# A change to a kernel

A Trainium2 kernel in raw Bass. Each change is traced through the code before it is run; then its result is given, and at the end why.

## The inputs

From the reference program:

~~~python
kernel_name = 'mk_gnn_ffn_d2_gnn_r32_12fd2e'
~~~

The reference program's inputs, by name, type and shape:

~~~text
x: float32 [3125, 256]
src: int32 [50000]
dst: int32 [50000]
L0_gnn_W1: float32 [256, 256]
L0_gnn_b1: float32 [256]
L0_gnn_W2: float32 [256, 256]
L0_gnn_b2: float32 [256]
L0_ffn_W_fx: float32 [256, 512]
L0_ffn_b_fx: float32 [512]
L0_ffn_W_x: float32 [256, 512]
L0_ffn_b_x: float32 [512]
L0_ffn_W_slice: float32 [64, 64]
L0_ffn_b_slice: float32 [64]
L0_ffn_W_q: float32 [64, 64]
L0_ffn_W_k: float32 [64, 64]
L0_ffn_W_v: float32 [64, 64]
L0_ffn_W_out: float32 [512, 256]
L0_ffn_b_out: float32 [256]
L0_ffn_temperature: float32 [1, 8, 1, 1]
L1_gnn_Wq: float32 [256, 256]
L1_gnn_bq: float32 [256]
L1_gnn_Wk: float32 [256, 256]
L1_gnn_bk: float32 [256]
L1_gnn_Wv: float32 [256, 256]
L1_gnn_bv: float32 [256]
L1_gnn_Wp: float32 [256, 256]
L1_gnn_bp: float32 [256]
L1_gnn_ln_g: float32 [256]
L1_gnn_ln_b: float32 [256]
L1_gnn_W1: float32 [1024, 256]
L1_gnn_b1: float32 [1024]
L1_gnn_W2: float32 [256, 1024]
L1_gnn_b2: float32 [256]
L1_ffn_router_w: float32 [32, 256]
L1_ffn_router_b: float32 [32]
L1_ffn_W1: float32 [32, 256, 64]
L1_ffn_b1: float32 [32, 64]
L1_ffn_W2: float32 [32, 64, 256]
L1_ffn_b2: float32 [32, 256]
~~~

## The kernel

This version passes the check below. Parts that the changes do not touch are left out, as marked.

~~~python
from contextlib import ExitStack
import numpy as np
import concourse.bass as bass
from concourse import mybir
F32 = mybir.dt.float32
BF16 = mybir.dt.bfloat16
I32 = mybir.dt.int32
U32 = mybir.dt.uint32
ALU = mybir.AluOpType
ACT = mybir.ActivationFunctionType
AX = mybir.AxisListType.X
P = 128
NODES = 3125
EDGES = 50000
C = 256
KC = C // P
TILES = -(-NODES // P)
ROWS = TILES * P
# ... lines 19 to 26 left out
ADD_LAG = 8
SPREAD_LAG = 2
PAD_DST = ROWS
U = 4
SUMW = C + 1
H0, D0, G0 = 8, 64, 64
INNER = H0 * D0
H1, D1 = 8, 32
ACCW = C + H1
MLP = 4 * C
MC = MLP // P
EXPERTS, HID = 32, C // 4
EC = EXPERTS * HID // P
EPS = 1e-5
def early(t, n):
    return isinstance(t, int) and t < n
def late(t, count, n):
    return isinstance(t, int) and t >= count - n
def pipeline(eng, count, unroll, stages, begin=None):
# ... lines 46 to 54 left out
    last = count // unroll
# ... lines 56 to 62 left out
def landed(t, slot, unroll):
    return (t - slot) * (16 // unroll) + 16
class Chain:
    def __init__(self, eng, sem, start, length):
        self.eng, self.sem, self.start, self.length, self.n = eng, sem, start, length, 0
    def __call__(self, ins):
        ins.then_inc(self.sem, 1)
# ... lines 70 to 72 left out
def chain(eng, sem, length, at=0):
    return lambda t: Chain(eng, sem, length * t + at, length)
WEIGHTS = ["l0_w1t", "l0_w2t", "l0_fx", "l0_slice_out", "l1_qt", "l1_kvt", "l1_pt", "l1_w1t", "l1_w2t",
           "router_t", "moe_w1", "moe_b1", "moe_w2", "moe_b2", "w_slice", "w_q", "w_k", "w_v", "b_fx_row",
           "l1_b1", "ln_g", "ln_b"]
# ... lines 78 to 85 stand in the diff
            return nc.dram_tensor(name, shape, F32, kind="Internal").ap()
        step_src_dram = dram("step_sources", (STEP_TABLE, P))
        kv_dram = dram("kv_rows", (ROWS, 2 * C))
        sums_dram = [dram(f"first_end_sums{u}", (ROWS + P, SUMW)) for u in range(U)]
        wt_dram = dram("slice_weights_t", (TILES, P, INNER))
# ... lines 91 to 97 stand in the diff
            eng.wait_ge(signal, value)
            carry_waits(eng)
        bank = [ctx.enter_context(nc.psum_tensor(f"bank{i}", [P, 512], F32)) for i in range(8)]
        x = sb("x", [P, TILES, C])
        acc = sb("acc", [P, TILES * ACCW])
        q_tab = sb("q_tab", [P, TILES * C])
        ident = sb("ident", [P, P])
        iota_row = sb("iota_row", [P, P])
        ones = sb("ones", [P, P])
# ... lines 107 to 113 left out
        bias = {name: sb("b_" + name, [P, a[name].shape[1]]) for name in BIASES}
        slice_out = sb("slice_out", [P, INNER // P, C])
        b1_mlp = sb("b1_mlp", [P, MC])
        w_logits = sb("w_logits", [P, KC, INNER])
        b_logits = sb("b_logits", [P, INNER])
        moe_mask = sb("moe_mask", [EXPERTS, EXPERTS * HID], BF16)
        countdown = sb("countdown", [P, EXPERTS])
# ... lines 121 to 125 left out
        def normalize_stages(i):
            stats_ready, rstd_ready, pool_chain = norm_sems[i]
            base = norms_before[i]
            norms_before[i] += TILES
            def pool_stage(pool):
                def body(t, u):
                    rs = rstd[:, i, u % 2:u % 2 + 1]
                    fence(pool, stats_ready, base + t + 1)
                    pool.tensor_scalar(rs, mean_var[:, i, u % 2, 1:2], EPS, None, ALU.add).then_inc(pool_chain, 1)
                    pool.wait_ge(pool_chain, base + t + 1)
# ... lines 136 to 142 left out
            def apply(dve, row, out, t, u, out_ready):
                dve.wait_ge(stats_ready, base + t + 1)
                dve.wait_ge(rstd_ready, base + t + 1)
# ... lines 146 to 157 left out
        with ExitStack() as scope:
            def sc(name, shape, dt=F32):
                return scope.enter_context(nc.sbuf_tensor(name, shape, dt))
# ... lines 161 to 165 left out
            tile_end, tile_no = sc("tile_end", [P, TILES - 1]), sc("tile_no", [P, TILES - 1])
# ... lines 167 to 176 left out
            def _(sp):
# ... lines 178 to 181 left out
                for name in BIASES:
                    sp.dma_start(bias[name][:], a[name].broadcast_to((P, a[name].shape[1]))).then_inc(s_w, 16)
# ... lines 184 to 261 left out
        s_xn, s_xt, s_xtc = sem("a_xn_ready"), sem("a_xn_transposed"), sem("a_xnt_copied")
        s_mm, s_added = sem("a_product_ready"), sem("a_added")
        s_nchain, s_addchain = sem("a_norm_chain"), sem("a_add_chain")
        s_kept, s_zeroed = sem("a_xn_kept"), sem("a_mean_tables_zeroed")
        with ExitStack() as scope:
            def sc(name, shape, dt=F32):
                return scope.enter_context(nc.sbuf_tensor(name, shape, dt))
# ... lines 269 to 278 left out
            def _(sp):
                sp.dma_start(w_xt[:], a["w_xt"]).then_inc(s_wx, 16)
                sp.dma_start(b_x[:], a["b_x"]).then_inc(s_wx, 16)
                for table in sums_dram:
                    sp.dma_start(table.rearrange("(t p) w -> p t w", p=P),
                                 q_tab[:, 0:SUMW].unsqueeze(1).broadcast_to((P, TILES + 1, SUMW))).then_inc(s_zeroed, 16)
                sp.wait_ge(s_zeroed, 16 * U)
            @block.gpsimd
            def _(pool):
                pipeline(pool, TILES, 2, [(0, pool_norm(pool))])
# ... lines 289 to 309 left out
                link(dve.tensor_tensor(bias["b1"][:], bias["b1"][:], bias["b2"][:], ALU.add))
                dve.wait_ge(s_fold, 2 * KC + 2)
                def row_of(t):
                    return x[:, bass.ds(t, 1), :].rearrange("p a c -> p (a c)")
# ... lines 314 to 318 left out
                def add(t, u):
                    dve.wait_ge(s_mm, t + 1)
                    row = x[:, bass.ds(t, 1), :].rearrange("p a c -> p (a c)")
                    link = Chain(dve, s_addchain, t, 1)
                    link(dve.tensor_tensor(row, row, bank[6 + u][:, 0:C], ALU.add))
                    dve.tensor_tensor(row, row, bias["b1"][:], ALU.add).then_inc(s_added, 1)
# ... lines 325 to 328 left out
            def _(act):
                def copy(t, u):
                    act.wait_ge(s_xt, t + 1)
                    if not early(t, 2):
                        act.wait_ge(s_mm, t - 1)
                    act.copy(xnt[:, u, :], bank[4 + u][:, 0:C]).then_inc(s_xtc, 1)
                def keep(t, u):
                    act.wait_ge(s_xn, t + 1)
                    act.copy(acc[:, bass.ds(t * ACCW, C)], xn[:, u, :]).then_inc(s_kept, 1)
                pipeline(act, TILES, 2, [(1, keep), (1, copy)])
                act.wait_ge(s_kept, TILES)
# ... lines 340 to 353 left out
                def turn_rows(t, u):
                    pe.wait_ge(s_xn, t + 1)
                    if not early(t, 2):
                        pe.wait_ge(s_xtc, t - 1)
                    for k in range(KC):
                        mm = pe.transpose(bank[4 + u][:, k * P:(k + 1) * P], xn[:, u, k * P:(k + 1) * P], ident[:])
                    mm.then_inc(s_xt, 1)
# ... lines 361 to 370 left out
        G = STEP_UNROLL
# ... lines 372 to 376 left out
        s_add = [sem(f"m_rows_added{u}") for u in range(U)]
        with ExitStack() as scope:
            def sc(name, shape, dt=F32):
                return scope.enter_context(nc.sbuf_tensor(name, shape, dt))
# ... lines 381 to 419 left out
                def add(s, u):
                    if not early(s, U):
                        pool.wait_ge(s_add[u % U], landed(s, u % U, U) - 16)
                    pool.wait_ge(s_target, s + 1)
                    fence(pool, s_total, s + 1)
                    pool.indirect_dma_start(out=sums_dram[u % U], in_=total[:, u % U, :], in_offset=None,
                                            out_offset=bass.IndirectOffsetOnAxis(ap=target[:, u:u + 1], axis=0),
                                            compute_op=ALU.add).then_inc(s_add[u % U], 16)
# ... lines 428 to 486 left out
        s_xn, s_xt, s_xtc = sem("b_xn_ready"), sem("b_xn_transposed"), sem("b_xnt_copied")
        s_log, s_shift, s_exp, s_wgt = sem("b_logits_ready"), sem("b_shifted"), sem("b_exp_ready"), sem("b_weights_ready")
        s_wsum, s_u, s_wt, s_wtc = sem("b_weights_summed"), sem("b_sliced"), sem("b_weights_transposed"), sem("b_wt_copied")
        s_c0, s_c1, s_c2, s_c3 = sem("b_mean_chain"), sem("b_norm_chain"), sem("b_shift_chain"), sem("b_weigh_chain")
        s_init, s_added = sem("b_zeroed"), sem("b_added")
        s_store = [sem(f"b_wt_stored{u}") for u in range(2)]
        s_load = [sem(f"b_sums_landed{u}") for u in range(2)]
        wsum = sb("wsum", [P, INNER])
        with ExitStack() as scope:
            def sc(name, shape, dt=F32):
                return scope.enter_context(nc.sbuf_tensor(name, shape, dt))
# ... lines 498 to 509 left out
                def load(t, u):
                    if not early(t, 2):
                        sp.wait_ge(s_mean, t - 1)
                    for i, table in enumerate(sums_dram):
                        sp.dma_start(sums[:, u % 2, i, :], table.rearrange("(t p) w -> p t w", p=P)[:, bass.ds(t, 1), :]
                                     ).then_inc(s_load[u % 2], 16)
                def store(t, u):
                    sp.wait_ge(s_wtc, t + 1)
                    sp.dma_start(wt_rows[:, bass.ds(t, 1), :], wt[:, u % 2:u % 2 + 1, :]).then_inc(s_store[u % 2], 16)
# ... lines 519 to 546 left out
                def row_of(t):
                    return x[:, bass.ds(t, 1), :].rearrange("p a c -> p (a c)")
# ... lines 549 to 644 left out
            def sc(name, shape, dt=F32):
                return scope.enter_context(nc.sbuf_tensor(name, shape, dt))
# ... lines 647 to 673 left out
                def link(ins):
                    ins.then_inc(s_cv, 1)
                    count[0] += 1
                    dve.wait_ge(s_cv, count[0])
# ... lines 678 to 715 left out
            def _(act):
                act.wait_ge(s_cv, C_SUB)
                act.activation(prob[:], prob[:], ACT.Exp).then_inc(s_ca, 1)
# ... lines 719 to 761 left out
            def _(sp):
                sp.wait_ge(s_cv, C_LAST)
                pairs = attended.rearrange("p (m two) c -> p two m c", two=2)
                for half in range(2):
                    sp.dma_start(slice_out[half * G0:(half + 1) * G0, :, :], pairs[:, half, :, :]).then_inc(s_pack, 16)
                sp.wait_ge(s_pack, 32)
        pool_norm, measure, apply = normalize_stages(0)
        s_o, s_xn, s_xt, s_xtc = sem("d_slices_ready"), sem("d_xn_ready"), sem("d_xn_transposed"), sem("d_xnt_copied")
        s_qkv, s_q, s_kv = sem("d_products_ready"), sem("d_queries_kept"), sem("d_kv_ready")
        s_c1, s_zero, s_added = sem("d_norm_chain"), sem("d_acc_zeroed"), sem("d_added")
        s_load = [sem(f"d_wt_landed{u}") for u in range(2)]
        s_store = [sem(f"d_kv_stored{u}") for u in range(2)]
        with ExitStack() as scope:
            def sc(name, shape, dt=F32):
                return scope.enter_context(nc.sbuf_tensor(name, shape, dt))
# ... lines 777 to 781 left out
            def _(sp):
                def load(t, u):
                    if not early(t, 2):
                        sp.wait_ge(s_o, t - 1)
                    sp.dma_start(wt[:, u:u + 1, :], wt_rows[:, bass.ds(t, 1), :]).then_inc(s_load[u], 16)
                pipeline(sp, TILES, 2, [(0, load)])
            @block.gpsimd
            def _(pool):
                pool.memset(acc[:], 0.0).then_inc(s_zero, 1)
                pipeline(pool, TILES, 2, [(1, pool_norm(pool))])
                pool.wait_ge(s_zero, 1)
            @block.vector
            def _(dve):
                def keep(t, u):
                    dve.wait_ge(s_qkv, t + 1)
                    dve.tensor_tensor(q_tab[:, bass.ds(t * C, C)], bank[4 + u][:, 0:C], bias["bq"][:], ALU.add
                                      ).then_inc(s_q, 1)
                    if not early(t, 2):
                        dve.wait_ge(s_store[u], landed(t, u, 2) - 16)
                    dve.tensor_tensor(kv[:, u, :], bank[6 + u][:], bias["bkv"][:], ALU.add).then_inc(s_kv, 1)
                def row_of(t):
                    return x[:, bass.ds(t, 1), :].rearrange("p a c -> p (a c)")
# ... lines 804 to 823 left out
                def store(t, u):
                    act.wait_ge(s_kv, t + 1)
                    act.dma_start(kv_rows[:, bass.ds(t, 1), :], kv[:, u:u + 1, :]).then_inc(s_store[u], 16)
# ... lines 827 to 858 left out
        s_idx, s_oh, s_oht, s_ohc = sem("e_index_ready"), sem("e_onehot_ready"), sem("e_onehot_transposed"), sem("e_oht_copied")
        s_qe, s_prod, s_clip, s_exp = sem("e_queries_spread"), sem("e_product_ready"), sem("e_scores_clipped"), sem("e_exp_ready")
        s_msg, s_sum, s_acc, s_c = sem("e_message_ready"), sem("e_sum_ready"), sem("e_accumulated"), sem("e_scores_ready")
        Q = SLOTS // 2
        G = STEP_UNROLL
        PAIRS, PG = STEPS_RUN // 2, G // 2
        s_land = [sem(f"e_kv_landed{u}") for u in range(Q)]
        with ExitStack() as scope:
            def sc(name, shape, dt=F32):
                return scope.enter_context(nc.sbuf_tensor(name, shape, dt))
# ... lines 869 to 892 left out
            def _(act):
# ... lines 894 to 898 left out
                def copy_onehot_t(q, u):
# ... lines 900 to 902 left out
                    act.copy(onehot_t[:, u % 2, :], bank[u % 2][:, 0:2 * P]).then_inc(s_ohc, 1)
                def fetch_index(q, u):
                    u %= Q
                    if not early(q, Q):
                        fence(act, s_land[u], pair_landed(q, u) - 32)
                    act.copy(index[:, u, :], src_step[:, bass.ds(2 * q, 2)]).then_inc(s_idx, 1)
                pipeline(act, PAIRS, PG, [(0, fetch_index), (2, exponent), (0, copy_onehot_t)])
            @block.vector
            def _(dve):
                heads = "p i (h d) -> p i h d"
                offsets = [None] * G
                def load_offsets(i, v):
                    if v == 0:
                        offsets[:] = nc.values_load_multi_w_load_instructions(
                            acc_off[0:1, bass.ds(2 * i, G)], engines=(mybir.EngineType.DVE,), min_val=0,
                            max_val=(TILES - 1) * ACCW)[1]
                def make_onehot(q, u):
                    if not early(q, Q):
                        dve.wait_ge(s_sum, 2 * (q - (Q - 1)))
                    dve.tensor_tensor(onehot[:, u % Q, :, :], iota_row[:].unsqueeze(1).broadcast_to((P, 2, P)),
                                      dst_step[:, bass.ds(2 * q, 2)].unsqueeze(2).broadcast_to((P, 2, P)),
                                      ALU.is_equal).then_inc(s_oh, 1)
                def product(q, u):
                    dve.wait_ge(s_qe, q + 1)
                    dve.wait_ge(s_land[u % Q], pair_landed(q, u % Q))
                    if not early(q, 1):
                        dve.wait_ge(s_c, q)
                    dve.scalar_tensor_tensor(out=prod, in0=bank[2 + u % 2][:].rearrange("p (i c) -> p i c", i=2),
                                             scalar=float(D1) ** -0.5, in1=kv[:, u % Q, :, 0:C],
                                             op0=ALU.mult, op1=ALU.mult).then_inc(s_prod, 1)
                def scores(q, u):
                    dve.wait_ge(s_prod, q + 1)
                    dve.tensor_reduce(score[:, u % 2, :, :], prod.rearrange(heads, h=H1), AX, ALU.add).then_inc(s_c, 1)
# ... lines 936 to 945 left out
                def accumulate(q, u):
                    for i in range(2):
# ... lines 948 to 950 left out
                        row = acc[:, bass.ds(offsets[(2 * u + i + ADD_LAG) % G], ACCW)]
                        dve.tensor_tensor(row, row, bank[4 + 2 * (u % 2) + i][:, 0:ACCW], ALU.add).then_inc(s_acc, 1)
# ... lines 953 to 956 left out
            def _(pe):
                offsets = [None] * G
                def load_offsets(i, v):
                    offsets[2 * v:2 * v + 2] = nc.values_load_multi_w_load_instructions(
                        q_off[0:1, bass.ds(2 * i, 2)], engines=(mybir.EngineType.PE,), min_val=0,
                        max_val=(TILES - 1) * C)[1]
# ... lines 963 to 969 left out
                def spread_queries(q, u):
# ... lines 971 to 973 left out
                    for i in range(2):
                        mm = pe.matmul(bank[2 + u % 2][:, i * C:(i + 1) * C], onehot_t[:, u % 2, i * P:(i + 1) * P],
                                       q_tab[:, bass.ds(offsets[(2 * u + i + SPREAD_LAG) % G], C)], start=True, stop=True)
                    mm.then_inc(s_qe, 1)
                def sum_messages(q, u):
                    pe.wait_ge(s_msg, q + 1)
                    for i in range(2):
                        if not early(q, 2):
                            pe.wait_ge(s_acc, 2 * (q - 2) + i + 1)
                        pe.matmul(bank[4 + 2 * (u % 2) + i][:, 0:ACCW], onehot[:, u % Q, i, :], msg[:, u % 2, i, :],
# ... lines 984 to 989 stand in the diff
        s_wv, s_wvt, s_wvtc, s_y = sem("f_attended_ready"), sem("f_attended_transposed"), sem("f_attended_t_copied"), sem("f_y_ready")
# ... lines 991 to 1002 stand in the diff
            inv_den = sc("f_inv_den", [P, H1])
            wv, wvt, feat = (sc("f_" + n, [P, 2, C]) for n in ("wv", "wvt", "feat"))
            y = sc("f_y", [P, C])
# ... lines 1006 to 1029 stand in the diff
            @block.vector
            def _(dve):
                heads = "p (h d) -> p h d"
                def row_of(t):
                    return x[:, bass.ds(t, 1), :].rearrange("p a c -> p (a c)")
                def attended(t, u):
# ... lines 1036 to 1040 left out
                    dve.tensor_tensor(wv[:, u, :].rearrange(heads, h=H1),
                                      acc[:, bass.ds(t * ACCW, C)].rearrange(heads, h=H1),
                                      inv_den[:].unsqueeze(2).broadcast_to((P, H1, D1)), ALU.mult).then_inc(s_wv, 1)
                    measure1(dve, Chain(dve, s_n0, t, 1), row_of(t), t, u)
                    apply1(dve, row_of(t), feat[:, u, :], t, u, s_feat)
                def y_and_norm(t, u):
# ... lines 1047 to 1056 left out
                def down_and_norm(t, u):
                    dve.wait_ge(s_down, t + 1)
                    link = Chain(dve, s_c3, 2 * t, 2)
                    link(dve.tensor_tensor(row_of(t), row_of(t), bank[3][:, 0:C], ALU.add))
                    link(dve.tensor_tensor(row_of(t), row_of(t), bias["b2m"][:], ALU.add))
# ... lines 1062 to 1112 stand in the diff
                    if not early(t, 2):
                        act.wait_ge(s_down, t - 1)
                    for m in range(MC):
                        ins = act.activation(hidden[:, u, m, :], bank[4 + m // 4][:, (m % 4) * P:(m % 4 + 1) * P], ACT.Gelu,
                                             bias=b1_mlp[:, m:m + 1])
                    ins.then_inc(s_gelu, 1)
                def copy_hnt(t, u):
                    act.wait_ge(s_hnt, t + 1)
                    if not early(t, 2):
                        act.wait_ge(s_hid, t - 1)
                    act.copy(hnt[:, u, :], bank[0][:, 0:C]).then_inc(s_hntc, 1)
                def copy_wvt(t, u):
                    act.wait_ge(s_wvt, t + 1)
# ... lines 1126 to 1175 stand in the diff
                                       start=(m == 0), stop=(m == MC - 1))
                    mm.then_inc(s_down, 1)
                def turn_xn(t, u):
                    pe.wait_ge(s_xn, t + 1)
                    pe.wait_ge(s_hntc, TILES if late(t, TILES, 3) else t + 3)
                    if late(t, TILES, 2):
                        pe.wait_ge(s_xntc, t)
                    turn(t, xn[:, u, :], bank[0][:, 0:C], s_xnt)
                def up(t, u):
# ... lines 1185 to 1192 left out
                    mm.then_inc(s_hid, 1)
                def attention_out(t, u):
                    pe.wait_ge(s_wvtc, TILES if late(t, TILES, 2) else t + 2)
# ... lines 1196 to 1201 left out
                def turn_hn(t, u):
# ... lines 1203 to 1205 left out
                    elif not early(t, 1):
                        pe.wait_ge(s_hntc, t)
                    turn(t, hn[:, u, :], bank[0][:, 0:C], s_hnt)
                def turn_wv(t, u):
                    pe.wait_ge(s_wv, t + 1)
                    if not early(t, 2):
                        pe.wait_ge(s_hn, t - 1)
# ... lines 1213 to 1220 stand in the diff
    import concourse.bacc as bacc
    from concourse.bass_utils import run_bass_kernel_spmd
    g = {k: np.asarray(v) for k, v in inputs.items()}
    def by_channel(m):
        return m.reshape(-1, P, m.shape[1]).transpose(1, 0, 2)
# ... lines 1226 to 1228 left out
    moe_w1 = g["L1_ffn_W1"].transpose(1, 0, 2).reshape(C, EXPERTS * HID)
# ... lines 1230 to 1260 left out
    out = nc.dram_tensor("out_rows", OUT_SHAPE, F32, kind="ExternalOutput").ap()
# ... lines 1262 to 1264 left out
~~~

## The check

Each version is built for the chip and then run in the instruction-level simulator with its race detector on. The run must end, and the outputs must be finite and agree with the reference within bounds. A version can fail by a data race, a semaphore race, a deadlock, NaN or inf, wrong values, a read of memory that it has not written, or a refusal by the build. The simulator fills memory that was never written with NaN and refuses most reads of bytes that still belong to an earlier tile.

## Change 1, to the kernel above

~~~diff
--- before.py
+++ after.py
@@ -78,8 +78,10 @@
 BIASES = ["b1", "b2", "b_slice", "b_out", "bq", "bkv", "bp", "b2m", "router_b", "temperature"]
 def build(nc, a, out):
     with ExitStack() as ctx:
+        held = []
         def sem(name):
-            return ctx.enter_context(nc.semaphore(name))
+            held.append(nc.alloc_semaphore(name=name))
+            return held[-1]
         def sb(name, shape, dt=F32):
             return ctx.enter_context(nc.sbuf_tensor(name, shape, dt))
         def dram(name, shape):
@@ -91,7 +93,7 @@
         kv_rows = kv_dram.rearrange("(t p) c -> p t c", p=P)
         wt_rows = wt_dram.rearrange("t p n -> p t n")
         out_rows = out.rearrange("(t p) c -> p t c", p=P)
-        s_fence = sem("fence")
+        s_fence = ctx.enter_context(nc.semaphore("fence"))
         def carry_waits(eng):
             eng.sem_inc(s_fence, 1)
         def fence(eng, signal, value):
@@ -984,6 +986,8 @@
                                   start=True, stop=True).then_inc(s_sum, 1)
                 pipeline(pe, PAIRS, PG, [(SPREAD_LAG // 2, spread_queries), (3, sum_messages), (0, turn_onehot)],
                          load_offsets)
+        picks_flat = w_logits[:].rearrange("p k n -> p (k n)")[:, 0:EXPERTS * TILES]
+        picks = picks_flat.rearrange("p (e t) -> p e t", e=EXPERTS)
         pool_norm1, measure1, apply1 = normalize_stages(0)
         pool_norm2, measure2, apply2 = normalize_stages(1)
         pool_norm3, measure3, apply3 = normalize_stages(2)
@@ -991,12 +995,9 @@
         s_feat, s_hn, s_hnt, s_hntc = sem("f_features_ready"), sem("f_hn_ready"), sem("f_hn_transposed"), sem("f_hnt_copied")
         s_hid, s_gelu, s_down = sem("f_hidden_ready"), sem("f_gelu_ready"), sem("f_down_ready")
         s_xn, s_xnt, s_xntc = sem("g_xn_ready"), sem("g_xn_transposed"), sem("g_xnt_copied")
-        s_route, s_pick, s_pickt, s_picktc = sem("g_router_ready"), sem("g_pick_ready"), sem("g_pick_transposed"), sem("g_pick_t_copied")
-        s_eh, s_relu, s_eo = sem("g_expert_hidden_ready"), sem("g_relu_ready"), sem("g_expert_out_ready")
-        s_done, s_pre = sem("g_rows_done"), sem("g_constants_ready")
-        s_c0, s_c1, s_c3, s_c4, s_c6 = sem("f_attended_chain"), sem("f_y_chain"), sem("f_down_chain"), sem("g_route_chain"), sem("g_out_chain")
+        s_route, s_pick, s_kept, s_pre = sem("g_router_ready"), sem("g_pick_ready"), sem("g_xn_kept"), sem("g_constants_ready")
+        s_c0, s_c1, s_c3, s_c4 = sem("f_attended_chain"), sem("f_y_chain"), sem("f_down_chain"), sem("g_route_chain")
         s_n0, s_n1, s_n3 = sem("f_feature_norm_chain"), sem("f_hn_chain"), sem("g_xn_chain")
-        s_store = [sem(f"g_rows_stored{u}") for u in range(2)]
         with ExitStack() as scope:
             def sc(name, shape, dt=F32):
                 return scope.enter_context(nc.sbuf_tensor(name, shape, dt))
@@ -1006,24 +1007,10 @@
             hn, hnt = sc("f_hn", [P, 2, C]), sc("f_hnt", [P, 2, C])
             units = q_tab[:].rearrange("p (m n) -> p m n", n=P)
             hidden = units[:, 0:2 * MC, :].rearrange("p (u m) n -> p u m n", u=2)
-            e_hidden = units[:, 2 * MC:2 * (MC + EC), :].rearrange("p (u m) n -> p u m n", u=2)
             xn, xnt = sc("g_xn", [P, 2, C]), sc("g_xnt", [P, 2, C])
             logit, is_max, rank, best = (sc("g_" + n, [P, k]) for n, k in (("logit", EXPERTS), ("is_max", EXPERTS),
                                                                           ("rank", EXPERTS), ("best", 1)))
-            pick = sc("g_pick", [P, 2, EXPERTS])
-            pick_t, pick_tb = sc("g_pick_t", [EXPERTS, 2, P]), sc("g_pick_tb", [EXPERTS, 2, P], BF16)
-            res = sc("g_res", [P, 2, C])
             block = scope.enter_context(nc.Block())
-            QC = 4
-            EQ = EC // QC
-            @block.sync
-            def _(sp):
-                def store(t, u):
-                    sp.wait_ge(s_done, t + 1)
-                    sp.dma_start(out_rows[:, bass.ds(t, 1), :], res[:, u:u + 1, :]).then_inc(s_store[u], 16)
-                pipeline(sp, TILES, 2, [(0, store)])
-                for u in range(2):
-                    sp.wait_ge(s_store[u], 16 * len(range(u, TILES, 2)))
             @block.gpsimd
             def _(pool):
                 pipeline(pool, TILES, 2, [(5, pool_norm3(pool)), (2, pool_norm2(pool)), (0, pool_norm1(pool))])
@@ -1062,51 +1049,32 @@
                     measure3(dve, Chain(dve, s_n3, t, 1), row_of(t), t, u)
                     if not early(t, 2):
                         dve.wait_ge(s_xnt, t - 1)
+                        dve.wait_ge(s_kept, t - 1)
                     apply3(dve, row_of(t), xn[:, u, :], t, u, s_xn)
                 def route(t, u):
                     dve.wait_ge(s_route, t + 1)
-                    if not early(t, 2):
-                        dve.wait_ge(s_pickt, t - 1)
                     link = Chain(dve, s_c4, 5 * t, 5)
                     link(dve.tensor_tensor(logit[:], bank[1][:, C:C + EXPERTS], bias["router_b"][:], ALU.add))
                     link(dve.tensor_reduce(best[:], logit[:], AX, ALU.max))
                     link(dve.tensor_scalar(is_max[:], logit[:], best[:], None, ALU.is_equal))
                     link(dve.tensor_tensor(rank[:], is_max[:], countdown[:], ALU.mult))
                     link(dve.tensor_reduce(best[:], rank[:], AX, ALU.max))
-                    dve.tensor_scalar(pick[:, u, :], countdown[:], best[:], None, ALU.is_equal).then_inc(s_pick, 1)
-                def finish(t, u):
-                    dve.wait_ge(s_eo, t + 1)
-                    if not early(t, 2):
-                        dve.wait_ge(s_store[u], landed(t, u, 2) - 16)
-                    dve.scalar_tensor_tensor(out=res[:, u, :], in0=bank[3][:, 0:C], scalar=0.0, in1=row_of(t),
-                                             op0=ALU.max, op1=ALU.add).then_inc(s_done, 1)
+                    dve.tensor_scalar(picks[:, :, bass.ds(t, 1)], countdown[:].unsqueeze(2), best[:], None, ALU.is_equal
+                                      ).then_inc(s_pick, 1)
                 dve.tensor_scalar(countdown[:], iota_row[:, 0:EXPERTS], -1.0, float(EXPERTS), ALU.mult, ALU.add
                                   ).then_inc(s_pre, 1)
                 dve.wait_ge(s_pre, 1)
-                pipeline(dve, TILES, 2, [(9, finish), (7, route), (5, down_and_norm), (2, y_and_norm), (0, attended)])
-                dve.wait_ge(s_done, TILES)
+                pipeline(dve, TILES, 2, [(7, route), (5, down_and_norm), (2, y_and_norm), (0, attended)])
+                dve.wait_ge(s_pick, TILES)
             @block.scalar
             def _(act):
-                def relu(t, u):
-                    for q in range(EQ):
-                        act.wait_ge(s_eh, t * EQ + q + 1)
-                        if q == 0 and not early(t, 2):
-                            act.wait_ge(s_eo, t - 1)
-                        for i in range(QC):
-                            m = q * QC + i
-                            ins = act.activation(e_hidden[:, u, m, :], bank[6 + q % 2][:, i * P:(i + 1) * P], ACT.Relu,
-                                                 bias=w["moe_b1"][:, m:m + 1])
-                        ins.then_inc(s_relu, 1)
-                def copy_pick_t(t, u):
-                    act.wait_ge(s_pickt, t + 1)
-                    if not early(t, 2):
-                        act.wait_ge(s_eo, t - 1)
-                    act.copy(pick_t[:, u, :], bank[1][0:EXPERTS, C + P:C + 2 * P]).then_inc(s_picktc, 1)
-                    act.copy(pick_tb[:, u, :], bank[1][0:EXPERTS, C + P:C + 2 * P]).then_inc(s_picktc, 1)
+                def keep(t, u):
+                    act.wait_ge(s_xn, t + 1)
+                    act.copy(acc[:, bass.ds(t * ACCW, C)], xn[:, u, :]).then_inc(s_kept, 1)
                 def copy_xnt(t, u):
                     act.wait_ge(s_xnt, t + 1)
                     if not early(t, 2):
-                        act.wait_ge(s_eh, (t - 1) * EQ)
+                        act.wait_ge(s_route, t - 1)
                     act.copy(xnt[:, u, :], bank[0][:, 0:C]).then_inc(s_xntc, 1)
                 def gelu(t, u):
                     act.wait_ge(s_hid, t + 1)
@@ -1126,50 +1094,25 @@
                     if not early(t, 2):
                         act.wait_ge(s_y, t - 1)
                     act.copy(wvt[:, u, :], bank[2][:, 0:C]).then_inc(s_wvtc, 1)
-                pipeline(act, TILES, 2, [(8, copy_pick_t), (8, relu), (1, copy_wvt), (6, copy_xnt), (4, gelu), (3, copy_hnt)])
+                pipeline(act, TILES, 2, [(1, copy_wvt), (4, gelu), (6, copy_xnt), (6, keep), (3, copy_hnt)])
+                act.wait_ge(s_kept, TILES)
             @block.tensor
             def _(pe):
                 def turn(t, rows, target, done):
                     for k in range(KC):
                         mm = pe.transpose(target[:, k * P:(k + 1) * P], rows[:, k * P:(k + 1) * P], ident[:])
                     mm.then_inc(done, 1)
-                def experts_out(t, u):
-                    pe.wait_ge(s_xn, TILES if late(t, TILES, 4) else t + 4)
-                    if late(t, TILES, 3):
-                        pe.wait_ge(s_done, t)
-                    for m in range(EC):
-                        if m % QC == 0:
-                            pe.wait_ge(s_relu, t * EQ + m // QC + 1)
-                        pe.matmul(bank[3][:, 0:C], e_hidden[:, u, m, :], w["moe_w2"][:, m, :], start=(m == 0), stop=False)
-                    pe.matmul(bank[3][:, 0:C], pick_t[:, u, :], w["moe_b2"][:], start=False, stop=True).then_inc(s_eo, 1)
-                def experts_hidden(t, u):
-                    pe.wait_ge(s_picktc, 2 * t + 2)
-                    for m in range(EC):
-                        q = m // QC
-                        if m % QC == 0 and not early(t * EQ + q, 2):
-                            pe.wait_ge(s_relu, t * EQ + q - 1)
-                        cols, target = slice(m * P, (m + 1) * P), bank[6 + q % 2][:, (m % QC) * P:(m % QC + 1) * P]
-                        for k in range(KC):
-                            pe.matmul(target, w["moe_w1"][:, k, cols], xnt[:, u, k * P:(k + 1) * P], start=(k == 0), stop=False)
-                        mm = pe.matmul(target, moe_mask[:, cols], pick_tb[:, u, :], start=False, stop=True)
-                        if m % QC == QC - 1:
-                            mm.then_inc(s_eh, 1)
                 def router(t, u):
                     pe.wait_ge(s_xntc, t + 1)
                     if not early(t, 1):
-                        pe.wait_ge(s_picktc, 2 * t)
+                        pe.wait_ge(s_pick, t)
                     for k in range(KC):
                         mm = pe.matmul(bank[1][:, C:C + EXPERTS], xnt[:, u, k * P:(k + 1) * P], w["router_t"][:, k, :],
                                        start=(k == 0), stop=(k == KC - 1))
                     mm.then_inc(s_route, 1)
-                def turn_pick(t, u):
-                    pe.wait_ge(s_pick, t + 1)
-                    pe.transpose(bank[1][0:EXPERTS, C + P:C + 2 * P], pick[:, u, :], ident[:]).then_inc(s_pickt, 1)
                 def down(t, u):
                     pe.wait_ge(s_gelu, t + 1)
-                    if not early(t, 4):
-                        pe.wait_ge(s_done, t - 3)
-                    elif not early(t, 1):
+                    if not early(t, 1):
                         pe.wait_ge(s_xn, t)
                     for m in range(MC):
                         mm = pe.matmul(bank[3][:, 0:C], hidden[:, u, m, :], w["l1_w2t"][:, m, :],
@@ -1213,8 +1156,287 @@
                     elif t == 1:
                         pe.wait_ge(s_wvtc, 1)
                     turn(t, wv[:, u, :], bank[2][:, 0:C], s_wvt)
-                pipeline(pe, TILES, 2, [(6, turn_xn), (8, turn_pick), (9, experts_out), (8, experts_hidden),
-                                        (7, router), (1, turn_wv), (5, down), (4, up), (3, turn_hn), (2, attention_out)])
+                pipeline(pe, TILES, 2, [(7, router), (1, turn_wv), (5, down), (4, up), (6, turn_xn), (2, attention_out),
+                                        (3, turn_hn)])
+        nc.clear_and_free_semaphores(held)
+        held.clear()
+        s_gc, s_gp, s_gd = sem("h_constants_ready"), sem("h_tensor_steps"), sem("h_vector_chain")
+        EPAIRS = EXPERTS // 2
+        MOE_STEPS = TILES + EPAIRS - 1
+        MOE_RUN = -(-MOE_STEPS // 4) * 4
+        ET = EXPERTS * TILES
+        BANKW = 512
+        ROWW = C + EXPERTS
+        sorted_dram = dram("rows_by_expert", (ROWS, ROWW))
+        out_dram = dram("expert_outputs", (ROWS, C))
+        hs = ExitStack()
+        def hsc(name, shape, dt=F32):
+            return hs.enter_context(nc.sbuf_tensor(name, shape, dt))
+        place = hsc("h_place", [P, TILES], U32)
+        walk = hsc("h_walk", [1, 2 * MOE_RUN], I32)
+        less = slice_out[:].rearrange("p m c -> p (m c)")[:, 0:ET]
+        FULL, REST = ET // P, ET % P
+        with ExitStack() as scope:
+            def sc(name, shape, dt=F32):
+                return scope.enter_context(nc.sbuf_tensor(name, shape, dt))
+            totals = sc("h_totals", [P, FULL + 1])
+            totals_b = sc("h_totals_b", [P, FULL + 1, P])
+            chosen = sc("h_chosen", [P, ET])
+            place_f = sc("h_place_f", [P, TILES])
+            tile_end = sc("h_tile_end", [1, TILES])
+            ends, bound = sc("h_ends", [1, EPAIRS - 1]), sc("h_bound", [1, EPAIRS - 1])
+            beyond = sc("h_beyond", [1, EPAIRS - 1, TILES])
+            passed = sc("h_passed", [1, MOE_RUN, EPAIRS - 1])
+            pair_f = sc("h_pair_f", [1, MOE_RUN])
+            block = scope.enter_context(nc.Block())
+            @block.gpsimd
+            def _(pool):
+                pool.memset(less, 1.0).then_inc(s_gc, 1)
+                pool.wait_ge(s_gc, 1)
+                pool.affine_select(out=less, in_=less, compare_op=ALU.is_gt, fill=0.0, base=0,
+                                   pattern=[[1, ET]], channel_multiplier=-1).then_inc(s_gc, 1)
+            @block.tensor
+            def _(pe):
+                pe.wait_ge(s_gc, 2)
+                for c in range(FULL + 1):
+                    n = P if c < FULL else REST
+                    mm = pe.matmul(bank[2][0:n, c:c + 1], picks_flat[:, c * P:c * P + n], ones[:, 0:1], start=True, stop=True)
+                mm.then_inc(s_gp, 1)
+                pe.wait_ge(s_gd, FULL + 3)
+                for b in range(-(-ET // BANKW)):
+                    first, last = b * BANKW, min(ET, (b + 1) * BANKW)
+                    used = [c for c in range(FULL + 1) if c * P < last]
+                    pe.matmul(bank[b][:, 0:last - first], less[:, 0:P], picks_flat[:, first:last], start=True, stop=False,
+                              skip_group_check=True)
+                    for c in used:
+                        n, lo = (P if c < FULL else REST), max(first, c * P)
+                        mm = pe.matmul(bank[b][:, lo - first:last - first], totals_b[0:n, c, :],
+                                       less[0:n, lo - c * P:last - c * P], start=False, stop=(c == used[-1]),
+                                       skip_group_check=True)
+                mm.then_inc(s_gp, 1)
+            @block.vector
+            def _(dve):
+                count = [0]
+                def link(ins):
+                    ins.then_inc(s_gd, 1)
+                    count[0] += 1
+                    dve.wait_ge(s_gd, count[0])
+                dve.wait_ge(s_gp, 1)
+                link(dve.tensor_copy(totals[:, 0:FULL], bank[2][:, 0:FULL]))
+                link(dve.tensor_copy(totals[0:REST, FULL:FULL + 1], bank[2][0:REST, FULL:FULL + 1]))
+                for c in range(FULL + 1):
+                    n = P if c < FULL else REST
+                    link(dve.tensor_scalar(totals_b[0:n, c, :], ones[0:n, :], totals[0:n, c:c + 1], None, ALU.mult))
+                dve.wait_ge(s_gp, 2)
+                for b in range(-(-ET // BANKW)):
+                    first, last = b * BANKW, min(ET, (b + 1) * BANKW)
+                    link(dve.tensor_tensor(chosen[:, first:last], bank[b][:, 0:last - first], picks_flat[:, first:last], ALU.mult))
+                link(dve.tensor_reduce(place_f[:], chosen[:].rearrange("p (e t) -> p t e", e=EXPERTS), AX, ALU.add))
+                link(dve.tensor_copy(place[:], place_f[:]))
+                for m in range(EPAIRS - 1):
+                    j = 2 * (m + 1) * TILES
+                    link(dve.tensor_copy(ends[:, m:m + 1], bank[j // BANKW][0:1, j % BANKW:j % BANKW + 1]))
+                link(dve.tensor_scalar(tile_end[:], iota_row[0:1, 0:TILES], float(P), float(P), ALU.mult, ALU.add))
+                link(dve.tensor_tensor(beyond[:], ends[:].unsqueeze(2).broadcast_to((1, EPAIRS - 1, TILES)),
+                                       tile_end[:].unsqueeze(1).broadcast_to((1, EPAIRS - 1, TILES)), ALU.is_gt))
+                link(dve.tensor_reduce(bound[:], beyond[:], AX, ALU.add))
+                link(dve.tensor_tensor(bound[:], bound[:], iota_row[0:1, 0:EPAIRS - 1], ALU.add))
+                link(dve.tensor_tensor(passed[:], bound[:].unsqueeze(1).broadcast_to((1, MOE_RUN, EPAIRS - 1)),
+                                       iota_row[0:1, 0:MOE_RUN].unsqueeze(2).broadcast_to((1, MOE_RUN, EPAIRS - 1)), ALU.is_lt))
+                link(dve.tensor_reduce(pair_f[:], passed[:], AX, ALU.add))
+                steps = walk[:].rearrange("p (s two) -> p s two", two=2)
+                link(dve.tensor_copy(steps[:, :, 0:1], pair_f[:].unsqueeze(2)))
+                link(dve.tensor_tensor(steps[:, :, 1:2], iota_row[0:1, 0:MOE_RUN].unsqueeze(2), pair_f[:].unsqueeze(2),
+                                       ALU.subtract))
+        s_idx, s_row = sem("i_place_ready"), sem("i_row_ready")
+        s_scat = [sem(f"i_rows_scattered{u}") for u in range(4)]
+        with ExitStack() as scope:
+            def sc(name, shape, dt=F32):
+                return scope.enter_context(nc.sbuf_tensor(name, shape, dt))
+            index, row = sc("i_index", [P, 4], U32), sc("i_row", [P, 4, ROWW])
+            block = scope.enter_context(nc.Block())
+            @block.scalar
+            def _(act):
+                def assemble(t, u):
+                    if not early(t, 4):
+                        act.wait_ge(s_scat[u], landed(t, u, 4) - 16)
+                    act.copy(row[:, u, 0:C], acc[:, bass.ds(t * ACCW, C)]).then_inc(s_row, 1)
+                    act.copy(row[:, u, C:ROWW].unsqueeze(2), picks[:, :, bass.ds(t, 1)]).then_inc(s_row, 1)
+                    act.copy(index[:, u:u + 1], place[:, bass.ds(t, 1)]).then_inc(s_row, 1)
+                pipeline(act, TILES, 4, [(0, assemble)])
+            @block.gpsimd
+            def _(pool):
+                def scatter(t, u):
+                    fence(pool, s_row, 3 * t + 3)
+                    pool.indirect_dma_start(out=sorted_dram, in_=row[:, u, :], in_offset=None,
+                                            out_offset=bass.IndirectOffsetOnAxis(ap=index[:, u:u + 1], axis=0)
+                                            ).then_inc(s_scat[u], 16)
+                pipeline(pool, TILES, 4, [(0, scatter)])
+                for u in range(4):
+                    pool.wait_ge(s_scat[u], 16 * len(range(u, TILES, 4)))
+        s_t, s_tc, s_ptc, s_b, s_bc = (sem("j_transposed"), sem("j_rows_t_copied"), sem("j_pick_t_copied"), sem("j_b2_ready"),
+                                       sem("j_b2_kept"))
+        s_load = [sem(f"j_rows_landed{u}") for u in range(4)]
+        rows_t, total = q_tab, acc
+        picks_t = hsc("h_picks_t", [EXPERTS, TILES * P], BF16)
+        with ExitStack() as scope:
+            def sc(name, shape, dt=F32):
+                return scope.enter_context(nc.sbuf_tensor(name, shape, dt))
+            row, pick_t = sc("j_row", [P, 4, ROWW]), sc("j_pick_t", [EXPERTS, 2, P])
+            block = scope.enter_context(nc.Block())
+            @block.sync
+            def _(sp):
+                ordered = sorted_dram.rearrange("(t p) c -> p t c", p=P)
+                def load(t, u):
+                    if not early(t, 4):
+                        sp.wait_ge(s_t, t - 3)
+                    sp.dma_start(row[:, u:u + 1, :], ordered[:, bass.ds(t, 1), :]).then_inc(s_load[u], 16)
+                pipeline(sp, TILES, 4, [(0, load)])
+            @block.tensor
+            def _(pe):
+                def turn_rows(t, u):
+                    pe.wait_ge(s_load[u], landed(t, u, 4))
+                    if not early(t, 2):
+                        pe.wait_ge(s_tc, t - 1)
+                        pe.wait_ge(s_ptc, 2 * (t - 1))
+                    for k in range(KC):
+                        pe.transpose(bank[u % 2][:, k * P:(k + 1) * P], row[:, u, k * P:(k + 1) * P], ident[:])
+                    pe.transpose(bank[u % 2][0:EXPERTS, C:C + P], row[:, u, C:ROWW], ident[:]).then_inc(s_t, 1)
+                def offset(t, u):
+                    pe.wait_ge(s_ptc, 2 * t + 2)
+                    if not early(t, 2):
+                        pe.wait_ge(s_bc, t - 1)
+                    pe.matmul(bank[2 + u % 2][:, 0:C], pick_t[:, u % 2, :], w["moe_b2"][:], start=True, stop=True
+                              ).then_inc(s_b, 1)
+                pipeline(pe, TILES, 4, [(0, turn_rows), (1, offset)])
+            @block.scalar
+            def _(act):
+                def copy_t(t, u):
+                    act.wait_ge(s_t, t + 1)
+                    act.copy(rows_t[:, bass.ds(t * C, C)], bank[u % 2][:, 0:C]).then_inc(s_tc, 1)
+                    if not early(t, 2):
+                        act.wait_ge(s_b, t - 1)
+                    act.copy(pick_t[:, u % 2, :], bank[u % 2][0:EXPERTS, C:C + P]).then_inc(s_ptc, 1)
+                    act.copy(picks_t[:, bass.ds(t * P, P)], bank[u % 2][0:EXPERTS, C:C + P]).then_inc(s_ptc, 1)
+                pipeline(act, TILES, 4, [(0, copy_t)])
+                act.wait_ge(s_tc, TILES)
+                act.wait_ge(s_ptc, 2 * TILES)
+            @block.vector
+            def _(dve):
+                def keep(t, u):
+                    dve.wait_ge(s_b, t + 1)
+                    dve.tensor_copy(total[:, bass.ds(t * C, C)], bank[2 + u % 2][:, 0:C]).then_inc(s_bc, 1)
+                pipeline(dve, TILES, 4, [(1, keep)])
+                dve.wait_ge(s_bc, TILES)
+        s_w1, s_hid, s_relu, s_eo, s_add = (sem("k_w1_copied"), sem("k_hidden_ready"), sem("k_relu_ready"), sem("k_out_ready"),
+                                            sem("k_added"))
+        with ExitStack() as scope:
+            def sc(name, shape, dt=F32):
+                return scope.enter_context(nc.sbuf_tensor(name, shape, dt))
+            w1, b1 = sc("k_w1", [P, 4, KC, P]), sc("k_b1", [P, 4])
+            hidden = sc("k_hidden", [P, 2, P])
+            block = scope.enter_context(nc.Block())
+            def pair_of(engine, s):
+                return nc.values_load_multi_w_load_instructions(walk[0:1, bass.ds(2 * s, 1)], engines=(engine,), min_val=0,
+                                                                max_val=EPAIRS - 1)[1][0]
+            def tile_of(engine, s):
+                return nc.values_load_multi_w_load_instructions(walk[0:1, bass.ds(2 * s + 1, 1)], engines=(engine,),
+                                                                min_val=0, max_val=TILES - 1)[1][0]
+            @block.scalar
+            def _(act):
+                def fetch(s, u):
+                    pair = pair_of(mybir.EngineType.Activation, s)
+                    if not early(s, 4):
+                        act.wait_ge(s_relu, s - 3)
+                    for k in range(KC):
+                        act.copy(w1[:, u, k, :], w["moe_w1"][:, k, bass.ds(pair * P, P)]).then_inc(s_w1, 1)
+                    act.copy(b1[:, u:u + 1], w["moe_b1"][:, bass.ds(pair, 1)]).then_inc(s_w1, 1)
+                def relu(s, u):
+                    act.wait_ge(s_hid, s + 1)
+                    act.wait_ge(s_w1, (KC + 1) * (s + 1))
+                    if not early(s, 2):
+                        act.wait_ge(s_eo, s - 1)
+                    act.activation(hidden[:, u % 2, :], bank[u % 2][:, 0:P], ACT.Relu, bias=b1[:, u:u + 1]).then_inc(s_relu, 1)
+                pipeline(act, MOE_RUN, 4, [(1, relu), (0, fetch)])
+            @block.tensor
+            def _(pe):
+                def hide(s, u):
+                    pair, tile = pair_of(mybir.EngineType.PE, s), tile_of(mybir.EngineType.PE, s)
+                    pe.wait_ge(s_w1, (KC + 1) * (s + 1))
+                    if not early(s, 2):
+                        pe.wait_ge(s_relu, s - 1)
+                    for k in range(KC):
+                        pe.matmul(bank[u % 2][:, 0:P], w1[:, u, k, :], rows_t[:, bass.ds(tile * C + k * P, P)],
+                                  start=(k == 0), stop=False)
+                    pe.matmul(bank[u % 2][:, 0:P], moe_mask[:, bass.ds(pair * P, P)], picks_t[:, bass.ds(tile * P, P)],
+                              start=False, stop=True).then_inc(s_hid, 1)
+                def put_out(s, u):
+                    pair = pair_of(mybir.EngineType.PE, s)
+                    pe.wait_ge(s_relu, s + 1)
+                    if not early(s, 2):
+                        pe.wait_ge(s_add, s - 1)
+                    pe.matmul(bank[2 + u % 2][:, 0:C], hidden[:, u % 2, :], moe_w2_flat[:, bass.ds(pair * C, C)],
+                              start=True, stop=True).then_inc(s_eo, 1)
+                moe_w2_flat = w["moe_w2"][:].rearrange("p m c -> p (m c)")
+                pipeline(pe, MOE_RUN, 4, [(2, put_out), (1, hide)])
+            @block.vector
+            def _(dve):
+                def add(s, u):
+                    tile = tile_of(mybir.EngineType.DVE, s)
+                    dve.wait_ge(s_eo, s + 1)
+                    if not early(s, 1):
+                        dve.wait_ge(s_add, s)
+                    row = total[:, bass.ds(tile * C, C)]
+                    dve.tensor_tensor(row, row, bank[2 + u % 2][:, 0:C], ALU.add).then_inc(s_add, 1)
+                pipeline(dve, MOE_RUN, 4, [(2, add)])
+                dve.wait_ge(s_add, MOE_RUN)
+        s_out, s_idx, s_done = sem("l_outputs_stored"), sem("l_place_ready"), sem("l_rows_done")
+        s_land = [sem(f"l_outputs_landed{u}") for u in range(4)]
+        s_store = [sem(f"l_rows_stored{u}") for u in range(4)]
+        with ExitStack() as scope:
+            def sc(name, shape, dt=F32):
+                return scope.enter_context(nc.sbuf_tensor(name, shape, dt))
+            index, got, res = sc("l_index", [P, 4], U32), sc("l_got", [P, 4, C]), sc("l_res", [P, 4, C])
+            block = scope.enter_context(nc.Block())
+            @block.sync
+            def _(sp):
+                sp.dma_start(out_dram.rearrange("(t p) c -> p t c", p=P),
+                             total[:, 0:TILES * C].rearrange("p (t c) -> p t c", c=C)).then_inc(s_out, 16)
+                def store(t, u):
+                    sp.wait_ge(s_done, t + 1)
+                    sp.dma_start(out_rows[:, bass.ds(t, 1), :], res[:, u:u + 1, :]).then_inc(s_store[u], 16)
+                pipeline(sp, TILES, 4, [(0, store)])
+                for u in range(4):
+                    sp.wait_ge(s_store[u], 16 * len(range(u, TILES, 4)))
+            @block.scalar
+            def _(act):
+                def fetch_index(t, u):
+                    if not early(t, 4):
+                        fence(act, s_land[u], landed(t, u, 4) - 16)
+                    act.copy(index[:, u:u + 1], place[:, bass.ds(t, 1)]).then_inc(s_idx, 1)
+                pipeline(act, TILES, 4, [(0, fetch_index)])
+            @block.gpsimd
+            def _(pool):
+                pool.wait_ge(s_out, 16)
+                def gather(t, u):
+                    if not early(t, 4):
+                        pool.wait_ge(s_done, t - 3)
+                    fence(pool, s_idx, t + 1)
+                    pool.indirect_dma_start(out=got[:, u, :], out_offset=None, in_=out_dram,
+                                            in_offset=bass.IndirectOffsetOnAxis(ap=index[:, u:u + 1], axis=0)
+                                            ).then_inc(s_land[u], 16)
+                pipeline(pool, TILES, 4, [(0, gather)])
+            @block.vector
+            def _(dve):
+                def finish(t, u):
+                    dve.wait_ge(s_land[u], landed(t, u, 4))
+                    if not early(t, 4):
+                        dve.wait_ge(s_store[u], landed(t, u, 4) - 16)
+                    dve.scalar_tensor_tensor(out=res[:, u, :], in0=got[:, u, :], scalar=0.0,
+                                             in1=x[:, bass.ds(t, 1), :].rearrange("p a c -> p (a c)"),
+                                             op0=ALU.max, op1=ALU.add).then_inc(s_done, 1)
+                pipeline(dve, TILES, 4, [(0, finish)])
+        hs.close()
 OUT_SHAPE = (ROWS, C)
 def kernel(**inputs):
     import ml_dtypes
~~~

### Trace

1. The hunks, in order.
 - `sem` now uses `nc.alloc_semaphore` and records into `held`. `s_fence` stays on the context manager.
 - `picks_flat`/`picks` alias `w_logits`. The `f` block loses its expert stages, its SP block, `res`, `pick` and `pick_t`.
 - `apply3` gains a wait on `s_kept`. `route` writes `picks`. ACT gains `keep` into `acc`. The router waits on `s_pick`, and `down` waits on `s_xn`. The PE and ACT stage orders change.
 - `held` is cleared and freed, then five blocks follow: h places, i scatter, j transpose, k experts by pair, l gather and store.

2. Constants: TILES = 25, ROWS = 3200, ET = 800, FULL = 6, REST = 32, EC = EPAIRS = 16, MOE_STEPS = 40, MOE_RUN = 40. `w_logits` has 2*512 = 1024 columns and `slice_out` has 4*256 = 1024, so both hold 800 fp32. Their earlier uses are in finished blocks.

3. Can the new PE order in `f` deadlock? Trip i is router(i-7), turn_wv(i-1), down(i-5), up(i-4), turn_xn(i-6), attention_out(i-2), turn_hn(i-3).
 - router needs `s_xntc` i-6 and `s_pick` i-7, both from trip i-1 of ACT and DVE.
 - turn_xn needs `s_xn` i-5 and `s_hntc` i-3, both from trip i-1.
 - attention_out needs `s_wvtc` i. copy_wvt(i-1) is first in ACT's trip, after turn_wv(i-1).
 - ACT's gelu(i-4), copy_xnt(i-6) and copy_hnt(i-3) follow PE's own order.
 - DVE's route(i-7) needs router(i-7), the first PE stage, and down_and_norm(i-5) needs down(i-5).
 No cycle appears.

4. Does moving attention_out before turn_hn lose a wait? turn_hn(i-3) presumably waits for `s_hn`, but turn_wv(i-1) precedes both and prints `pe.wait_ge(s_hn, t - 1)`, which is i-2, so hn(i-3) is finished. At i = 26 no turn_wv remains, and attention_out(24) then rests on its left-out lines. Those cannot be judged here.

5. Buffers in `f`. `xn[:, u]` is read by turn_xn and keep, and `apply3` waits `s_xnt` and `s_kept` at t-1, which covers t-2. `xnt` is read only by router, and copy_xnt waits `s_route` t-1. Bank 1 is rewritten at t only after `s_pick >= t`, when logit(t-1) has been read; that also protects `best`. Bank 3 is reused by down(t) after `s_xn >= t`. keep(t) overwrites `acc` columns that attended(t) read before xn(t) existed on the in-order DVE. All are closed by printed waits.

6. The semaphore clear: could an increment still be in flight, or a new block see old values? The `f` block ends with waits on `s_pick` and `s_kept`. DMA loads are waited on by their consumers or by the engine that issued them. `s_fence`, whose increments nobody waits on, is excluded from `held`. The norm semaphores are cleared, but no norm stage follows. The clear stands between two Blocks and no barrier is printed after it. Whether the call or the Block supplies one is builder behaviour, and the Trainium skill does not say. This stays a residual risk.

7. Block h. `affine_select` keeps j-p > 0, so `less[k, j]` = 1 for k < j. The first matmul counts partitions below p, and the rest add totals of columns before n.
 - Bank 0 takes c = 0..3 and bank 1 takes c = 0..6, ending at 288 columns with n = 32.
 - One `start=True` covers the whole bank range and the rest accumulate. The Trainium skill's PSUM page says a flagless matmul adds where the bit is set, which the first matmul set on every used column.
 - DVE links before PE's second part: 2 copies + 7 scalars = 9 = FULL+3.
 - `totals_b[0:32, 6]` is written before it is read, and so is `totals[0:32, 6]`.

8. The walk. `ends[m]` reads row 0 of column 50(m+1), at most 750, inside bank 1; on partition 0 the lower-partition count is zero, so it is the base of that expert pair.
 - `bound[m]` = m + floor((ends-1)/128), or m when ends = 0. Pair m therefore stops on the tile holding its last row, and pair m+1 starts on that same tile.
 - At s = 39, `bound[14] <= 38`, so pair = 15 and tile = 24. At s = 0, pair = 0 and tile = 0.
 - A needless visit adds zero, since the mask suppresses rows of other experts. Indices stay in 0..15 and 0..24.

9. Block i. `landed(4,0,4)-16` = 16, and t = 24 waits 96. Each `assemble` increments `s_row` by 3 and scatter waits 3t+3. Row width is 288 on both sides. Each row, padding included, has exactly one pick because countdown values are distinct, so places form a permutation of 0..3199; every row of `sorted_dram` is written once. Pool waits for all scatters, e.g. 7*16 = 112 for u = 0.

10. Block j. SP reuses slot u after `s_t >= t-3`. turn_rows(t) reuses the bank of t-2 after `s_tc` t-1 and `s_ptc` 2(t-1). `pick_t` is rewritten after `s_b` t-1. The transposed pick occupies columns 256..383 on 32 partitions. `total` reuses `acc` after the scatter block, and `rows_t` reuses `q_tab`, whose `hidden` view is finished.

11. Block k. fetch(s) reuses `w1` slot s%4 after relu(s-4), which follows hide(s-4). relu(s) waits `s_eo` s-1 for the `hidden` slot. put_out(s) waits `s_relu` s+1 and `s_add` s-1 for its bank. add(s) waits `s_add >= s`, ordering repeated adds to one tile. Trip i on PE is put_out(i-2) then hide(i-1), and ACT does relu(i-1) then fetch(i). relu(i-2) needs only hide(i-2) from trip i-1, so there is no cycle.

12. Block l. SP stores `total`; Pool waits `s_out` 16 before gathering, as the Trainium skill's DMA page requires for a DMA that reads what another wrote. `got` is reused after `s_done` t-3, `index` after the landed count under a fence, and `res` after `s_store`. The result max(got,0)+x equals the former `finish`.

13. Space and legality. The removed `res`, `pick` and `pick_t` free memory. Block l needs about 8.2 KB plus 6.8 KB of `hs`, below the `f` scope's at least 15 KB plus what it lost. Block h is about 11 KB. `hs` tensors open and close outside the scopes in nested order. GpSimd touches only SBUF, and VectorE reads one PSUM tensor per instruction.

14. Weighing. No certain fault was found. The riskiest new item is the reuse of cleared semaphores (step 6), followed by attention_out(24). The riskiest new data access is the pair-wise accumulation into `total`, closed by `dve.wait_ge(s_add, s)`. The forecast is a pass, with a semaphore race at the clear as the main alternative.

Verdict before the run: it passes the check (chance of passing: 69 in 100).

### Result

The version failed with a semaphore race.

~~~text
SemaphoreRace: PE (I-10819) waits for semaphore $101 h_constants_ready >= 2 but is not ordered after Pool (I-10809) (cleared it to 0), which can make it false again: on hardware the wait may pass before that, after it, or never.
~~~

## Trying a fix

Step 6 named it: `nc.clear_and_free_semaphores(held)` runs on Pool (I-10809), and `h_constants_ready` takes freed number $101, so PE's wait for 2 (I-10819) is unordered after the clear. Giving h unrecycled semaphores lets h's closing barrier order the clear before later blocks.

~~~diff
--- before.py
+++ after.py
@@ -1159,7 +1159,8 @@
                 pipeline(pe, TILES, 2, [(7, router), (1, turn_wv), (5, down), (4, up), (6, turn_xn), (2, attention_out),
                                         (3, turn_hn)])
+        s_gc, s_gp, s_gd = (ctx.enter_context(nc.semaphore(n)) for n in ("h_constants_ready", "h_tensor_steps",
+                                                                        "h_vector_chain"))
         nc.clear_and_free_semaphores(held)
         held.clear()
-        s_gc, s_gp, s_gd = sem("h_constants_ready"), sem("h_tensor_steps"), sem("h_vector_chain")
         EPAIRS = EXPERTS // 2
         MOE_STEPS = TILES + EPAIRS - 1
~~~

The three h semaphores are allocated before the free and are not in `held`, so the clear cannot touch them. Blocks i to l reuse cleared numbers only after h ends, where Pool has passed the clear. This assumes that a Block ends with a barrier, as data passed between blocks without waits suggests. Three more semaphores are live, fewer than the change removed from f. A fault hidden in h to l is the main risk. Chance of passing: 77 in 100.

The patched version passed the check.

The run bears out that the clear of h's semaphores was the fault, and that nothing else in the change fails the check; the patched version was not run on a chip. The patch cures the fault: PE's first wait is on a semaphore that Pool never clears. It gives up the recycling of three numbers, held to the end of the build. A barrier between the clear and block h would mend it too. That a Block ends with a barrier stays an inference.

## Why change 1 failed

The rule that decides the case is that a wait that is to follow a clear of its semaphore must be ordered after it, or the clear can make it false again; it comes from the message. That engines have independent streams and meet only through semaphores comes from the Trainium skill's architecture page. Before the change every name from `sem` stayed on `ctx`, so no number was cleared and handed out again in mid-kernel.

On a chip the same gap is real: PE could read `less` before Pool's `affine_select` finishes, if an old value of 2 or more were still in the semaphore. Its old user and value are not printed, so whether a chip would go wrong cannot be told here.

The trace in hindsight. Step 6 went wrong. It noted that the clear "stands between two Blocks and no barrier is printed after it", then left the matter as "builder behaviour" and "a residual risk". Two printed facts pointed the other way: the new names are allocated directly after the clear, so freed numbers can return, and the first PE statement of block h is a bare `pe.wait_ge(s_gc, 2)` on one of them. Asking what orders that wait after the clear finds no line.

Step 6 also looked mainly at what came before the clear, the final waits of `f`, and said nothing of the first wait after it. Step 14 named the right alternative but ranked it under a pass. The patched version keeps the clear where it stood and moves only h's three names out of its reach.

Step 8's formula is right and only its wording is loose: when `ends` is 0 the count is 0, so `bound` is m, as it says, but the reason given for pair m stopping on "the tile holding its last row" does not fit that empty case. The range of the indices still holds.

To carry over. When a change clears and frees semaphores in the middle of a kernel and allocates new ones, take each engine's first wait on a new name that can take a cleared number whose old value could already meet the wait, and find what orders it after the clear: the clearing engine's own program order, a barrier, or a wait that only a signal given after the clear can meet; with none of these, count it as a race.
